# Prologue schedule of the bag-MLP kernel: load order on the SP queue, late W1 chunks, and one-hot encoding one tile at a time

A Trainium2 kernel in raw Bass, reviewed for correctness before it was run.

## The reference

~~~python
import numpy as np
import jax
import jax.numpy as jnp
def _softmax(x, axis=-1):
    return jax.nn.softmax(x, axis=axis)
def _gelu(x):
    return jax.nn.gelu(x, approximate=True)
def _silu(x):
    return jax.nn.silu(x)
def _sigmoid(x):
    return jax.nn.sigmoid(x)
def _layernorm(x, axis=-1, eps=1e-05):
    m = jnp.mean(x, axis=axis, keepdims=True)
    v = jnp.var(x, axis=axis, keepdims=True)
    return (x - m) / jnp.sqrt(v + eps)
def _scatter_add(tgt, idx, src, axis=0):
    return tgt.at[idx].add(src)
def _segment_sum(src, seg, n):
    return jax.ops.segment_sum(src, seg, n)
kernel_name = 'mk_rec_standalone_d1_rec_r8_5c6e7b'
def setup_inputs(seed: int=0):
    np.random.seed(seed)
    _w = jnp.asarray
    def _rec_inputs():
        import jax
        import jax.numpy as jnp
        _rk = jax.random.key(seed)
        r_x = jnp.stack([jax.random.randint(jax.random.fold_in(jax.random.fold_in(_rk, 1), 0), (2048,), 8, 4992, jnp.int32), jax.random.randint(jax.random.fold_in(jax.random.fold_in(_rk, 1), 1), (2048,), 138, 40001, jnp.int32), jax.random.randint(jax.random.fold_in(jax.random.fold_in(_rk, 1), 2), (2048,), 9, 39986, jnp.int32), jax.random.randint(jax.random.fold_in(jax.random.fold_in(_rk, 1), 3), (2048,), 140, 39909, jnp.int32), jax.random.randint(jax.random.fold_in(jax.random.fold_in(_rk, 1), 4), (2048,), 46, 39997, jnp.int32), jax.random.randint(jax.random.fold_in(jax.random.fold_in(_rk, 1), 5), (2048,), 73, 39997, jnp.int32), jax.random.randint(jax.random.fold_in(jax.random.fold_in(_rk, 1), 6), (2048,), 49, 39958, jnp.int32), jax.random.randint(jax.random.fold_in(jax.random.fold_in(_rk, 1), 7), (2048,), 4, 39877, jnp.int32), jax.random.randint(jax.random.fold_in(jax.random.fold_in(_rk, 1), 8), (2048,), 36, 39950, jnp.int32), jax.random.randint(jax.random.fold_in(jax.random.fold_in(_rk, 1), 9), (2048,), 10, 39885, jnp.int32), jax.random.randint(jax.random.fold_in(jax.random.fold_in(_rk, 1), 10), (2048,), 24, 39999, jnp.int32), jax.random.randint(jax.random.fold_in(jax.random.fold_in(_rk, 1), 11), (2048,), 47, 39985, jnp.int32), jax.random.randint(jax.random.fold_in(jax.random.fold_in(_rk, 1), 12), (2048,), 60, 39917, jnp.int32), jax.random.randint(jax.random.fold_in(jax.random.fold_in(_rk, 1), 13), (2048,), 60, 39998, jnp.int32), jax.random.randint(jax.random.fold_in(jax.random.fold_in(_rk, 1), 14), (2048,), 14, 39940, jnp.int32), jax.random.randint(jax.random.fold_in(jax.random.fold_in(_rk, 1), 15), (2048,), 71, 39977, jnp.int32), jax.random.randint(jax.random.fold_in(jax.random.fold_in(_rk, 1), 16), (2048,), 103, 39989, jnp.int32), jax.random.randint(jax.random.fold_in(jax.random.fold_in(_rk, 1), 17), (2048,), 2, 39995, jnp.int32), jax.random.randint(jax.random.fold_in(jax.random.fold_in(_rk, 1), 18), (2048,), 94, 39954, jnp.int32), jax.random.randint(jax.random.fold_in(jax.random.fold_in(_rk, 1), 19), (2048,), 70, 39990, jnp.int32), jax.random.randint(jax.random.fold_in(jax.random.fold_in(_rk, 1), 20), (2048,), 27, 39993, jnp.int32), jax.random.randint(jax.random.fold_in(jax.random.fold_in(_rk, 1), 21), (2048,), 0, 39970, jnp.int32), jax.random.randint(jax.random.fold_in(jax.random.fold_in(_rk, 1), 22), (2048,), 94, 40001, jnp.int32), jax.random.randint(jax.random.fold_in(jax.random.fold_in(_rk, 1), 23), (2048,), 17, 39986, jnp.int32), jax.random.randint(jax.random.fold_in(jax.random.fold_in(_rk, 1), 24), (2048,), 38, 39995, jnp.int32), jax.random.randint(jax.random.fold_in(jax.random.fold_in(_rk, 1), 25), (2048,), 7, 40001, jnp.int32), jax.random.randint(jax.random.fold_in(jax.random.fold_in(_rk, 1), 26), (2048,), 18, 39962, jnp.int32), jax.random.randint(jax.random.fold_in(jax.random.fold_in(_rk, 1), 27), (2048,), 20, 39979, jnp.int32), jax.random.randint(jax.random.fold_in(jax.random.fold_in(_rk, 1), 28), (2048,), 11, 4998, jnp.int32), jax.random.randint(jax.random.fold_in(jax.random.fold_in(_rk, 1), 29), (2048,), 49, 39977, jnp.int32), jax.random.randint(jax.random.fold_in(jax.random.fold_in(_rk, 1), 30), (2048,), 3, 4991, jnp.int32), jax.random.randint(jax.random.fold_in(jax.random.fold_in(_rk, 1), 31), (2048,), 12, 39945, jnp.int32), jax.random.randint(jax.random.fold_in(jax.random.fold_in(_rk, 1), 32), (2048,), 47, 4995, jnp.int32), jax.random.randint(jax.random.fold_in(jax.random.fold_in(_rk, 1), 33), (2048,), 14, 39985, jnp.int32), jax.random.randint(jax.random.fold_in(jax.random.fold_in(_rk, 1), 34), (2048,), 165, 39881, jnp.int32), jax.random.randint(jax.random.fold_in(jax.random.fold_in(_rk, 1), 35), (2048,), 73, 39988, jnp.int32), jax.random.randint(jax.random.fold_in(jax.random.fold_in(_rk, 1), 36), (2048,), 22, 39949, jnp.int32), jax.random.randint(jax.random.fold_in(jax.random.fold_in(_rk, 1), 37), (2048,), 22, 39997, jnp.int32), jax.random.randint(jax.random.fold_in(jax.random.fold_in(_rk, 1), 38), (2048,), 15, 39877, jnp.int32), jax.random.randint(jax.random.fold_in(jax.random.fold_in(_rk, 1), 39), (2048,), 1, 39991, jnp.int32), jax.random.randint(jax.random.fold_in(jax.random.fold_in(_rk, 1), 40), (2048,), 70, 39853, jnp.int32), jax.random.randint(jax.random.fold_in(jax.random.fold_in(_rk, 1), 41), (2048,), 11, 4999, jnp.int32), jax.random.randint(jax.random.fold_in(jax.random.fold_in(_rk, 1), 42), (2048,), 164, 39998, jnp.int32), jax.random.randint(jax.random.fold_in(jax.random.fold_in(_rk, 1), 43), (2048,), 67, 39857, jnp.int32), jax.random.randint(jax.random.fold_in(jax.random.fold_in(_rk, 1), 44), (2048,), 7, 39999, jnp.int32), jax.random.randint(jax.random.fold_in(jax.random.fold_in(_rk, 1), 45), (2048,), 61, 39929, jnp.int32), jax.random.randint(jax.random.fold_in(jax.random.fold_in(_rk, 1), 46), (2048,), 0, 39986, jnp.int32), jax.random.randint(jax.random.fold_in(jax.random.fold_in(_rk, 1), 47), (2048,), 15, 4999, jnp.int32), jax.random.randint(jax.random.fold_in(jax.random.fold_in(_rk, 1), 48), (2048,), 80, 4989, jnp.int32), jax.random.randint(jax.random.fold_in(jax.random.fold_in(_rk, 1), 49), (2048,), 69, 39999, jnp.int32), jax.random.randint(jax.random.fold_in(jax.random.fold_in(_rk, 1), 50), (2048,), 113, 39998, jnp.int32), jax.random.randint(jax.random.fold_in(jax.random.fold_in(_rk, 1), 51), (2048,), 110, 39911, jnp.int32), jax.random.randint(jax.random.fold_in(jax.random.fold_in(_rk, 1), 52), (2048,), 36, 39989, jnp.int32), jax.random.randint(jax.random.fold_in(jax.random.fold_in(_rk, 1), 53), (2048,), 24, 39998, jnp.int32), jax.random.randint(jax.random.fold_in(jax.random.fold_in(_rk, 1), 54), (2048,), 25, 39946, jnp.int32), jax.random.randint(jax.random.fold_in(jax.random.fold_in(_rk, 1), 55), (2048,), 50, 40001, jnp.int32), jax.random.randint(jax.random.fold_in(jax.random.fold_in(_rk, 1), 56), (2048,), 42, 39958, jnp.int32), jax.random.randint(jax.random.fold_in(jax.random.fold_in(_rk, 1), 57), (2048,), 45, 39978, jnp.int32), jax.random.randint(jax.random.fold_in(jax.random.fold_in(_rk, 1), 58), (2048,), 49, 39983, jnp.int32), jax.random.randint(jax.random.fold_in(jax.random.fold_in(_rk, 1), 59), (2048,), 28, 39996, jnp.int32), jax.random.randint(jax.random.fold_in(jax.random.fold_in(_rk, 1), 60), (2048,), 30, 5000, jnp.int32), jax.random.randint(jax.random.fold_in(jax.random.fold_in(_rk, 1), 61), (2048,), 28, 39947, jnp.int32), jax.random.randint(jax.random.fold_in(jax.random.fold_in(_rk, 1), 62), (2048,), 24, 39973, jnp.int32), jax.random.randint(jax.random.fold_in(jax.random.fold_in(_rk, 1), 63), (2048,), 5, 39983, jnp.int32), jax.random.randint(jax.random.fold_in(jax.random.fold_in(_rk, 1), 64), (2048,), 12, 39940, jnp.int32), jax.random.randint(jax.random.fold_in(jax.random.fold_in(_rk, 1), 65), (2048,), 72, 39998, jnp.int32), jax.random.randint(jax.random.fold_in(jax.random.fold_in(_rk, 1), 66), (2048,), 10, 39991, jnp.int32), jax.random.randint(jax.random.fold_in(jax.random.fold_in(_rk, 1), 67), (2048,), 5, 4993, jnp.int32), jax.random.randint(jax.random.fold_in(jax.random.fold_in(_rk, 1), 68), (2048,), 3, 39993, jnp.int32), jax.random.randint(jax.random.fold_in(jax.random.fold_in(_rk, 1), 69), (2048,), 9, 39966, jnp.int32), jax.random.randint(jax.random.fold_in(jax.random.fold_in(_rk, 1), 70), (2048,), 35, 39986, jnp.int32), jax.random.randint(jax.random.fold_in(jax.random.fold_in(_rk, 1), 71), (2048,), 0, 39997, jnp.int32), jax.random.randint(jax.random.fold_in(jax.random.fold_in(_rk, 1), 72), (2048,), 10, 39951, jnp.int32), jax.random.randint(jax.random.fold_in(jax.random.fold_in(_rk, 1), 73), (2048,), 3, 4988, jnp.int32), jax.random.randint(jax.random.fold_in(jax.random.fold_in(_rk, 1), 74), (2048,), 13, 39857, jnp.int32), jax.random.randint(jax.random.fold_in(jax.random.fold_in(_rk, 1), 75), (2048,), 40, 39921, jnp.int32), jax.random.randint(jax.random.fold_in(jax.random.fold_in(_rk, 1), 76), (2048,), 17, 39957, jnp.int32), jax.random.randint(jax.random.fold_in(jax.random.fold_in(_rk, 1), 77), (2048,), 19, 39996, jnp.int32), jax.random.randint(jax.random.fold_in(jax.random.fold_in(_rk, 1), 78), (2048,), 32, 4996, jnp.int32), jax.random.randint(jax.random.fold_in(jax.random.fold_in(_rk, 1), 79), (2048,), 32, 39930, jnp.int32), jax.random.randint(jax.random.fold_in(jax.random.fold_in(_rk, 1), 80), (2048,), 78, 39980, jnp.int32), jax.random.randint(jax.random.fold_in(jax.random.fold_in(_rk, 1), 81), (2048,), 7, 39921, jnp.int32), jax.random.randint(jax.random.fold_in(jax.random.fold_in(_rk, 1), 82), (2048,), 39, 39957, jnp.int32), jax.random.randint(jax.random.fold_in(jax.random.fold_in(_rk, 1), 83), (2048,), 29, 39953, jnp.int32), jax.random.randint(jax.random.fold_in(jax.random.fold_in(_rk, 1), 84), (2048,), 2, 39861, jnp.int32), jax.random.randint(jax.random.fold_in(jax.random.fold_in(_rk, 1), 85), (2048,), 33, 39916, jnp.int32), jax.random.randint(jax.random.fold_in(jax.random.fold_in(_rk, 1), 86), (2048,), 76, 39910, jnp.int32), jax.random.randint(jax.random.fold_in(jax.random.fold_in(_rk, 1), 87), (2048,), 9, 39828, jnp.int32), jax.random.randint(jax.random.fold_in(jax.random.fold_in(_rk, 1), 88), (2048,), 74, 4998, jnp.int32), jax.random.randint(jax.random.fold_in(jax.random.fold_in(_rk, 1), 89), (2048,), 30, 4991, jnp.int32), jax.random.randint(jax.random.fold_in(jax.random.fold_in(_rk, 1), 90), (2048,), 82, 39965, jnp.int32), jax.random.randint(jax.random.fold_in(jax.random.fold_in(_rk, 1), 91), (2048,), 19, 39979, jnp.int32), jax.random.randint(jax.random.fold_in(jax.random.fold_in(_rk, 1), 92), (2048,), 17, 39999, jnp.int32), jax.random.randint(jax.random.fold_in(jax.random.fold_in(_rk, 1), 93), (2048,), 5, 39971, jnp.int32), jax.random.randint(jax.random.fold_in(jax.random.fold_in(_rk, 1), 94), (2048,), 39, 39930, jnp.int32), jax.random.randint(jax.random.fold_in(jax.random.fold_in(_rk, 1), 95), (2048,), 10, 40001, jnp.int32), jax.random.randint(jax.random.fold_in(jax.random.fold_in(_rk, 1), 96), (2048,), 77, 39930, jnp.int32), jax.random.randint(jax.random.fold_in(jax.random.fold_in(_rk, 1), 97), (2048,), 88, 39930, jnp.int32), jax.random.randint(jax.random.fold_in(jax.random.fold_in(_rk, 1), 98), (2048,), 0, 39969, jnp.int32), jax.random.randint(jax.random.fold_in(jax.random.fold_in(_rk, 1), 99), (2048,), 3, 39988, jnp.int32)], axis=1)
        return r_x
    r_x = _rec_inputs()
    def _L0_rec_setup():
        import jax, jax.numpy as jnp
        import numpy as np
        B, M, N, D, C = (1024, 100, 5000, 256, 625)
        key = jax.random.key(seed)
        ks = jax.random.split(key, 5)
        x = jax.random.randint(ks[0], (B, M), 0, N + 1)
        s1 = 1.0 / np.sqrt(N).astype(np.float32)
        W1 = jax.random.uniform(ks[1], (D, N), minval=-s1, maxval=s1, dtype=jnp.float32)
        b1 = jax.random.uniform(ks[2], (D,), minval=-s1, maxval=s1, dtype=jnp.float32)
        s2 = 1.0 / np.sqrt(D).astype(np.float32)
        W2 = jax.random.uniform(ks[3], (C, D), minval=-s2, maxval=s2, dtype=jnp.float32)
        b2 = jax.random.uniform(ks[4], (C,), minval=-s2, maxval=s2, dtype=jnp.float32)
        return {'x': x, 'W1': W1, 'b1': b1, 'W2': W2, 'b2': b2}
    _L0_rec_all = _L0_rec_setup()
    _L0_rec_in = {k: v for k, v in _L0_rec_all.items() if k in ('W1', 'b1', 'W2', 'b2')}
    del _L0_rec_all
    return {'r_x': r_x, 'L0_rec_W1': _L0_rec_in['W1'], 'L0_rec_b1': _L0_rec_in['b1'], 'L0_rec_W2': _L0_rec_in['W2'], 'L0_rec_b2': _L0_rec_in['b2']}
def reference(r_x, L0_rec_W1, L0_rec_b1, L0_rec_W2, L0_rec_b2):
    import jax
    import jax.numpy as jnp
    def _L0_rec_ref(x, W1, b1, W2, b2):
        import jax, jax.numpy as jnp
        import numpy as np
        B, M, N, D, C = (1024, 100, 5000, 256, 625)
        b, n = (x.shape[0], W1.shape[1])
        bipr = jnp.zeros((b, n + 1), jnp.float32)
        bipr = bipr.at[jnp.arange(b)[:, None], x].set(1.0)
        bipr = bipr[:, :-1]
        h = bipr @ W1.T + b1
        return h @ W2.T + b2
    y = _L0_rec_ref(r_x, L0_rec_W1, L0_rec_b1, L0_rec_W2, L0_rec_b2)
    return y
_drawn_inputs = setup_inputs
def setup_inputs(seed=0):
    import zlib
    import numpy as np
    out = dict(_drawn_inputs(seed))
    spreads = {}
    factors = {}
    for name, (base, spread) in spreads.items():
        noise = np.random.default_rng([zlib.crc32(name.encode()), seed]).standard_normal(out[name].shape)
        drawn = base * np.exp(spread * noise) if base else spread * noise
        out[name] = jnp.asarray(drawn.astype(out[name].dtype))
    for name, factor in factors.items():
        out[name] = (out[name] * factor).astype(out[name].dtype)
    return out
~~~

## The kernel before

This version passed the check below.

~~~python
import concourse.bass as bass
from concourse import mybir
from contextlib import ExitStack
def bag_mlp_kernel(nc: bass.Bass, x_t: bass.AP, w1_t: bass.AP, b1: bass.AP, w2_t: bass.AP, b2: bass.AP,
                   out: bass.AP):
    fp32, f32r = mybir.dt.float32, mybir.dt.float32r
    i32, fp8 = mybir.dt.int32, mybir.dt.float8e4
    ALU = mybir.AluOpType
    ACT = mybir.ActivationFunctionType
    P = 128
    M, ROWS = x_t.shape
    N, D = w1_t.shape
    C = w2_t.shape[1]
    NT = ROWS // P
    KT = -(-N // P)
    TAIL = N - (KT - 1) * P
    DC = D // P
    DROPPED = N
    ONE_BITS = 0x42600000
    STEP_BITS = 0x0C000000
    LO_WORDS = P // 4
    HI_WORDS = KT // 4
    WORDS = LO_WORDS + HI_WORDS
    BANK = 512
    BR = BANK // KT
    GR = 2 * BR
    GROUPS = -(-P // GR)
    CUTS = [0, 10, 18, 26, 34, KT]
    WCH = 4
    NWCH = KT // WCH
    STAGES = 4
    PE_CH = 5
    CS = [0, (C + 1) // 2, C]
    HT_COL = 320
    ctx = ExitStack()
    with ctx:
        def sb(name, shape, dt):
            return ctx.enter_context(nc.sbuf_tensor(name, shape, dt))
        def sem(name):
            return ctx.enter_context(nc.semaphore(name))
        w1_parts = sb("w1_parts", [P, KT, 2, D], f32r)
        w1_stage = sb("w1_stage", [P, STAGES, WCH, D], fp32)
        hits = sb("hits", [P, 2, KT, P], f32r)
        onehot = sb("onehot", [P, 2, P, WORDS], i32)
        x_sb = sb("x_sb", [P, ROWS], i32)
        x_wrap = sb("x_wrap", [P, 2 * P], i32)
        lo_key = sb("lo_key", [P, 2 * P], i32)
        hi_key = sb("hi_key", [P, 2 * P], i32)
        lo_bits = sb("lo_bits", [P, 2 * P], i32)
        hi_bits = sb("hi_bits", [P, 2 * P], i32)
        w2_sb = sb("w2_sb", [P, DC, C], fp32)
        b1_sb = sb("b1_sb", [P, DC], fp32)
        b2_sb = sb("b2_sb", [P, C], fp32)
        ident = sb("ident", [P, P], fp32)
        ident_neg = sb("ident_neg", [P, P], f32r)
        h_high = sb("h_high", [P, D], fp32)
        h_sb = sb("h_sb", [P, D], fp32)
        ht_sb = sb("ht_sb", [P, DC, P], fp32)
        y_sb = sb("y_sb", [P, 2, C], fp32)
        counts = ctx.enter_context(nc.psum_tensor("counts", [P, 2, 2, BANK], fp32))
        h_ps = ctx.enter_context(nc.psum_tensor("h_ps", [P, 2, BANK], fp32))
        y_ps = ctx.enter_context(nc.psum_tensor("y_ps", [P, 2, BANK], fp32))
        x_landed = [sem("x_first_landed"), sem("x_rest_landed")]
        w_landed = [sem(f"w_landed{s}") for s in range(STAGES)]
        tail_zeroed = sem("tail_zeroed")
        small_landed = sem("small_landed")
        ident_made = sem("ident_made")
        w_high = sem("w_high")
        neg_made = sem("neg_made")
        low_summed = sem("low_summed")
        low_copied = sem("low_copied")
        low_ready = sem("low_ready")
        prep = sem("prep")
        onehot_ready = sem("onehot_ready")
        counted = sem("counted")
        hit_ready = sem("hit_ready")
        first_done = sem("first_done")
        high_copied = sem("high_copied")
        h_ready = sem("h_ready")
        ht_done = sem("ht_done")
        ht_ready = sem("ht_ready")
        y_done = sem("y_done")
        y_ready = sem("y_ready")
        stored = [sem("stored0"), sem("stored1")]
        onehot8 = onehot[:, :, :, :].bitcast(fp8)
        block = ctx.enter_context(nc.Block())
        @block.sync
        def _(sp):
            sp.dma_start(x_sb[0:M, 0:2 * P], x_t[:, 0:2 * P]).then_inc(x_landed[0], 16)
            for c in range(NWCH):
                s = c % STAGES
                if STAGES <= c < STAGES + PE_CH:
                    sp.wait_ge(low_summed, c - STAGES + 1)
                elif c >= STAGES + PE_CH:
                    sp.wait_ge(low_ready, c - STAGES - PE_CH + 1)
                k0 = c * WCH
                full = WCH if c < NWCH - 1 else WCH - 1
                src = w1_t[k0 * P:(k0 + full) * P, :].rearrange("(k p) d -> p k d", p=P)
                sp.dma_start(w1_stage[:, s, 0:full, :], src).then_inc(w_landed[s], 16)
                if c == NWCH - 1:
                    sp.wait_ge(tail_zeroed, 1)
                    sp.dma_start(w1_stage[0:TAIL, s, full, :], w1_t[(KT - 1) * P:N, :]).then_inc(w_landed[s], 16)
                if c == STAGES - 1:
                    sp.dma_start(x_sb[0:M, 2 * P:ROWS], x_t[:, 2 * P:ROWS]).then_inc(x_landed[1], 16)
                if c == NWCH - 3:
                    sp.dma_start(w2_sb[:, :, :], w2_t.rearrange("(c p) n -> p c n", p=P)).then_inc(small_landed, 16)
                    sp.dma_start(b1_sb[:, :], b1).then_inc(small_landed, 16)
                    sp.dma_start(b2_sb[:, :], b2.rearrange("(a n) -> a n", a=1).broadcast_to([P, C])).then_inc(small_landed, 16)
            with sp.Fori(0, NT // 2) as i:
                for s in range(2):
                    sp.wait_ge(y_ready, 2 * i + s + 1)
                    sp.dma_start(out[bass.ds((2 * i + s) * P, P), :], y_sb[:, s, :]).then_inc(stored[s], 16)
            for s in range(2):
                sp.wait_ge(stored[s], 16 * (NT // 2))
        @block.gpsimd
        def _(pool):
            nc.gpsimd.memset(ident[:, :], 0.0).then_inc(ident_made, 1)
            pool.wait_ge(ident_made, 1)
            nc.gpsimd.affine_select(out=ident[:, :], in_=ident[:, :], compare_op=ALU.not_equal, fill=1.0,
                                    base=0, pattern=[[-1, P]], channel_multiplier=1).then_inc(ident_made, 1)
            pool.wait_ge(low_ready, NWCH - STAGES - PE_CH)
            nc.gpsimd.memset(w1_stage[:, (NWCH - 1) % STAGES, WCH - 1, :], 0.0).then_inc(tail_zeroed, 1)
        def w_arrived(eng, c):
            eng.wait_ge(w_landed[c % STAGES], 16 * (c // STAGES + 1 + (c == NWCH - 1)))
        def low_ps(c):
            return y_ps[:, :, :] if c % 2 == 0 else counts[:, 1, :, :]
        @block.scalar
        def _(act):
            def split_high(c):
                w_arrived(act, c)
                nc.scalar.activation(w1_parts[:, c * WCH:(c + 1) * WCH, 0, :], w1_stage[:, c % STAGES, :, :],
                                     ACT.Copy).then_inc(w_high, 1)
            def copy_low(c):
                act.wait_ge(low_summed, c + 1)
                nc.scalar.activation(w1_parts[:, c * WCH:(c + 1) * WCH, 1, :].rearrange("p (b a) d -> p b a d", b=2),
                                     low_ps(c).rearrange("p b (a d) -> p b a d", d=D), ACT.Copy).then_inc(low_copied, 1)
            def make_hits(t, par, g):
                act.wait_ge(counted, t * GROUPS + g + 1)
                rows = min(GR, P - g * GR)
                if rows == GR:
                    src = counts[:, g % 2, :, 0:BR * KT].rearrange("p b (r k) -> p k b r", k=KT)
                    dst = hits[:, par, :, g * GR:(g + 1) * GR].rearrange("p k (b r) -> p k b r", b=2)
                else:
                    src = counts[:, g % 2, 0, 0:rows * KT].rearrange("p (r k) -> p k r", k=KT)
                    dst = hits[:, par, :, g * GR:P]
                nc.scalar.activation(dst, src, ACT.Sign).then_inc(hit_ready, 1)
            def copy_high(t, par):
                act.wait_ge(first_done, t + 1)
                act.wait_ge(h_ready, t)
                nc.scalar.activation(h_high[:, :], h_ps[:, par, 0:D], ACT.Copy).then_inc(high_copied, 1)
            def add_b1(t):
                act.wait_ge(ht_done, t + 1)
                for c in range(DC):
                    nc.scalar.activation(ht_sb[:, c, :], y_ps[:, c, HT_COL:HT_COL + P], ACT.Identity,
                                         bias=b1_sb[:, c:c + 1]).then_inc(ht_ready, 1)
            def tile(t, par):
                copy_high(t - 1, 1 - par)
                add_b1(t - 1)
                for g in range(GROUPS):
                    make_hits(t + 1, 1 - par, g)
            act.wait_ge(ident_made, 2)
            nc.scalar.activation(ident_neg[:, :], ident[:, :], ACT.Copy, scale=-1.0).then_inc(neg_made, 1)
            split_high(0)
            for c in range(1, NWCH - 1):
                split_high(c)
                if c - 1 < PE_CH:
                    copy_low(c - 1)
            for g in range(GROUPS):
                make_hits(0, 0, g)
            split_high(NWCH - 1)
            for g in range(GROUPS):
                make_hits(1, 1, g)
            act.wait_ge(small_landed, 48)
            with act.Fori(0, (NT - 2) // 2) as i:
                tile(2 * i + 1, 1)
                tile(2 * i + 2, 0)
            for t in range(NT - 2, NT):
                copy_high(t, t % 2)
                add_b1(t)
        @block.vector
        def _(dve):
            steps = 9
            def keys(pair):
                n = [0]
                def step(ins):
                    n[0] += 1
                    ins.then_inc(prep, 1)
                def sofar():
                    dve.wait_ge(prep, steps * pair + n[0])
                x = x_sb[0:M, bass.ds(pair * 2 * P, 2 * P)]
                step(nc.vector.tensor_scalar(x, x, -8192.0, 8191.0, ALU.max, ALU.min))
                sofar()
                step(nc.vector.tensor_scalar(x_wrap[0:M, :], x, 0.0, float(DROPPED + 1), ALU.is_lt, ALU.mult))
                sofar()
                step(nc.vector.scalar_tensor_tensor(x, x, 0.0, x_wrap[0:M, :], ALU.add, ALU.add))
                sofar()
                step(nc.vector.tensor_scalar(lo_bits[0:M, :], x, 26, STEP_BITS,
                                             ALU.logical_shift_left, ALU.bitwise_and))
                step(nc.vector.tensor_scalar(hi_bits[0:M, :], x, 19, STEP_BITS,
                                             ALU.logical_shift_left, ALU.bitwise_and))
                step(nc.vector.tensor_scalar(lo_key[0:M, :], x, P - 4, None, ALU.bitwise_and))
                step(nc.vector.tensor_scalar(hi_key[0:M, :], x, -4 * P, None, ALU.bitwise_and))
                sofar()
                step(nc.vector.tensor_scalar(lo_bits[0:M, :], lo_bits[0:M, :], ONE_BITS, None, ALU.bitwise_or))
                step(nc.vector.tensor_scalar(hi_bits[0:M, :], hi_bits[0:M, :], ONE_BITS, None, ALU.bitwise_or))
                sofar()
                assert n[0] == steps
            def encode(par, before=None, tiles=1):
                if before is not None:
                    dve.wait_ge(counted, before)
                half = slice(par * P, (par + tiles) * P)
                words = onehot[0:M, par:par + tiles, :, :].rearrange("p s r w -> p (s r) w")
                for w in range(WORDS):
                    lo = w < LO_WORDS
                    key, bits = (lo_key, lo_bits) if lo else (hi_key, hi_bits)
                    value = 4 * w if lo else 4 * P * (w - LO_WORDS)
                    last = nc.vector.scalar_tensor_tensor(words[:, :, w], key[0:M, half], float(value),
                                                          bits[0:M, half].bitcast(fp32), ALU.is_equal, ALU.mult)
                last.then_inc(onehot_ready, tiles)
            def split_low(c):
                w_arrived(dve, c)
                dve.wait_ge(w_high, c + 1)
                nc.vector.tensor_tensor(w1_parts[:, c * WCH:(c + 1) * WCH, 1, :], w1_stage[:, c % STAGES, :, :],
                                        w1_parts[:, c * WCH:(c + 1) * WCH, 0, :].bitcast(fp32),
                                        ALU.subtract).then_inc(low_ready, 1)
            def add_parts(t, par):
                dve.wait_ge(high_copied, t + 1)
                dve.wait_ge(ht_done, t)
                nc.vector.tensor_tensor(h_sb[:, :], h_ps[:, par, D:2 * D], h_high[:, :], ALU.add).then_inc(h_ready, 1)
            def add_b2(t, par, stores=None):
                if stores is not None:
                    dve.wait_ge(stored[par], stores)
                for c in range(2):
                    dve.wait_ge(y_done, 2 * t + c + 1)
                    last = nc.vector.tensor_tensor(y_sb[:, par, CS[c]:CS[c + 1]], y_ps[:, c, 0:CS[c + 1] - CS[c]],
                                                   b2_sb[:, CS[c]:CS[c + 1]], ALU.add)
                last.then_inc(y_ready, 1)
            dve.wait_ge(x_landed[0], 16)
            keys(0)
            encode(0, tiles=2)
            for c in range(PE_CH, NWCH - 1):
                split_low(c)
            dve.wait_ge(x_landed[1], 16)
            keys(1)
            split_low(NWCH - 1)
            encode(0, before=2 * GROUPS, tiles=2)
            dve.wait_ge(small_landed, 48)
            for t in range(2):
                add_parts(t, t)
                if t == 1:
                    keys(2)
                    encode(0, before=3 * GROUPS)
                add_b2(t, t)
            with dve.Fori(1, (NT - 4) // 2) as i:
                add_parts(2 * i, 0)
                encode(1, before=(2 * i + 2) * GROUPS)
                add_b2(2 * i, 0, stores=16 * i)
                add_parts(2 * i + 1, 1)
                keys(i + 2)
                encode(0, before=(2 * i + 3) * GROUPS)
                add_b2(2 * i + 1, 1, stores=16 * i)
            for t in range(NT - 4, NT):
                add_parts(t, t % 2)
                if t == NT - 4:
                    encode(1, before=(t + 2) * GROUPS)
                add_b2(t, t % 2, stores=16 * (t // 2))
        @block.tensor
        def _(pe):
            def count(par, g):
                for r in range(min(GR, P - g * GR)):
                    row = g * GR + r
                    at = r % BR * KT
                    last = nc.tensor.matmul(counts[:, g % 2, r // BR, at:at + KT], onehot8[0:M, par, row, 0:P],
                                            onehot8[0:M, par, row, P:P + KT], start=True, stop=True)
                last.then_inc(counted, 1)
            def counts_read(t, g):
                if g >= 2:
                    pe.wait_ge(hit_ready, t * GROUPS + g - 1)
            def first_layer(par, k0, k1):
                for k in range(k0, k1):
                    last = nc.tensor.matmul(h_ps[:, par, :], hits[:, par, k, :],
                                            w1_parts[:, k, :, :].rearrange("p a d -> p (a d)"),
                                            start=(k == 0), stop=(k == KT - 1))
                if k1 == KT:
                    last.then_inc(first_done, 1)
            def transposes(t):
                pe.wait_ge(h_ready, t + 1)
                if not isinstance(t, int) or t > 0:
                    pe.wait_ge(y_ready, t)
                for c in range(DC):
                    last = nc.tensor.transpose(y_ps[:, c, HT_COL:HT_COL + P], h_sb[:, c * P:(c + 1) * P], ident[:, :])
                last.then_inc(ht_done, 1)
            def second_layer(t, b):
                if b == 0:
                    pe.wait_ge(ht_ready, DC * (t + 1))
                for c in range(DC):
                    last = nc.tensor.matmul(y_ps[:, b, 0:CS[b + 1] - CS[b]], ht_sb[:, c, :],
                                            w2_sb[:, c, CS[b]:CS[b + 1]], start=(c == 0), stop=(c == DC - 1))
                last.then_inc(y_done, 1)
            def tile(t, par):
                pe.wait_ge(hit_ready, (t + 1) * GROUPS)
                pe.wait_ge(h_ready, t - 1)
                first_layer(par, CUTS[0], CUTS[1] - 1)
                pe.wait_ge(onehot_ready, t + 2)
                first_layer(par, CUTS[1] - 1, CUTS[1])
                transposes(t - 1)
                count(1 - par, 0)
                for g in range(1, GROUPS - 1):
                    counts_read(t + 1, g)
                    first_layer(par, CUTS[g], CUTS[g + 1])
                    count(1 - par, g)
                counts_read(t + 1, GROUPS - 1)
                second_layer(t - 1, 0)
                count(1 - par, GROUPS - 1)
                second_layer(t - 1, 1)
            pe.wait_ge(ident_made, 2)
            for c in range(PE_CH):
                w_arrived(pe, c)
                if c >= 2:
                    pe.wait_ge(low_copied, c - 1)
                k0, s, half = c * WCH, c % STAGES, WCH // 2
                for b in range(2):
                    nc.tensor.matmul(low_ps(c)[:, b, :], ident[:, :],
                                     w1_stage[:, s, b * half:(b + 1) * half, :].rearrange("p a d -> p (a d)"),
                                     start=True, stop=False)
                if c == 0:
                    pe.wait_ge(neg_made, 1)
                pe.wait_ge(w_high, c + 1)
                for b in range(2):
                    last = nc.tensor.matmul(low_ps(c)[:, b, :], ident_neg[:, :],
                                            w1_parts[:, k0 + b * half:k0 + (b + 1) * half, 0, :], start=False, stop=True)
                last.then_inc(low_summed, 1)
            pe.wait_ge(onehot_ready, 1)
            pe.wait_ge(low_copied, PE_CH)
            for g in range(GROUPS):
                counts_read(0, g)
                count(0, g)
            pe.wait_ge(hit_ready, GROUPS)
            for c in range(NWCH):
                if c >= PE_CH:
                    pe.wait_ge(low_ready, c - PE_CH + 1)
                first_layer(0, c * WCH, (c + 1) * WCH)
                if 1 <= c < GROUPS + 1:
                    counts_read(1, c - 1)
                    count(1, c - 1)
            with pe.Fori(0, (NT - 2) // 2) as i:
                tile(2 * i + 1, 1)
                tile(2 * i + 2, 0)
            t = NT - 1
            pe.wait_ge(hit_ready, NT * GROUPS)
            pe.wait_ge(h_ready, t - 1)
            first_layer(t % 2, 0, CUTS[1])
            transposes(t - 1)
            first_layer(t % 2, CUTS[1], CUTS[2])
            second_layer(t - 1, 0)
            second_layer(t - 1, 1)
            first_layer(t % 2, CUTS[2], KT)
            transposes(t)
            second_layer(t, 0)
            second_layer(t, 1)
def kernel(r_x, L0_rec_W1, L0_rec_b1, L0_rec_W2, L0_rec_b2):
    import numpy as np
    import concourse.bacc as bacc
    from concourse import mybir as mb
    from concourse.bass_utils import run_bass_kernel_spmd
    arrays = {
        "x_t": np.ascontiguousarray(np.asarray(r_x).T),
        "w1_t": np.ascontiguousarray(np.asarray(L0_rec_W1).T),
        "b1": np.ascontiguousarray(np.asarray(L0_rec_b1).reshape(-1, 128).T),
        "w2_t": np.ascontiguousarray(np.asarray(L0_rec_W2).T),
        "b2": np.ascontiguousarray(L0_rec_b2),
    }
    rows, width = arrays["x_t"].shape[1], arrays["w2_t"].shape[1]
    nc = bacc.Bacc("TRN2", target_bir_lowering=False, num_devices=1)
    args = [nc.dram_tensor(name, a.shape, mb.dt.from_np(a.dtype), kind="ExternalInput").ap()
            for name, a in arrays.items()]
    out = nc.dram_tensor("y", (rows, width), mb.dt.float32, kind="ExternalOutput").ap()
    bag_mlp_kernel(nc, *args, out)
    return run_bass_kernel_spmd(nc, [arrays], core_ids=[0]).results[0]["y"]
~~~

## The change

The change shortens the prologue in which W1 arrives and is split into high and low parts. The rest of `x_t` and the small operands (`w2_t`, `b1`, `b2`) take new places among the W1 chunk loads on the SP queue. The last two W1 chunks (from `LATE`) are split only after the first tile's hits are made. The one-hot words for tiles 2 and 3 are encoded separately, so the refill of each half of `onehot` waits for the count of its own tile.

~~~diff
--- before.py
+++ after.py
@@ -28,8 +28,9 @@
     CUTS = [0, 10, 18, 26, 34, KT]
     WCH = 4
     NWCH = KT // WCH
     STAGES = 4
+    LATE = NWCH - 2
     PE_CH = 5
     CS = [0, (C + 1) // 2, C]
     HT_COL = 320
     ctx = ExitStack()
@@ -99,14 +100,13 @@
                 sp.dma_start(w1_stage[:, s, 0:full, :], src).then_inc(w_landed[s], 16)
                 if c == NWCH - 1:
                     sp.wait_ge(tail_zeroed, 1)
                     sp.dma_start(w1_stage[0:TAIL, s, full, :], w1_t[(KT - 1) * P:N, :]).then_inc(w_landed[s], 16)
-                if c == STAGES - 1:
+                if c == STAGES + 1:
                     sp.dma_start(x_sb[0:M, 2 * P:ROWS], x_t[:, 2 * P:ROWS]).then_inc(x_landed[1], 16)
-                if c == NWCH - 3:
-                    sp.dma_start(w2_sb[:, :, :], w2_t.rearrange("(c p) n -> p c n", p=P)).then_inc(small_landed, 16)
-                    sp.dma_start(b1_sb[:, :], b1).then_inc(small_landed, 16)
-                    sp.dma_start(b2_sb[:, :], b2.rearrange("(a n) -> a n", a=1).broadcast_to([P, C])).then_inc(small_landed, 16)
+                sp.dma_start(w2_sb[:, :, :], w2_t.rearrange("(c p) n -> p c n", p=P)).then_inc(small_landed, 16)
+                sp.dma_start(b1_sb[:, :], b1).then_inc(small_landed, 16)
+                sp.dma_start(b2_sb[:, :], b2.rearrange("(a n) -> a n", a=1).broadcast_to([P, C])).then_inc(small_landed, 16)
             with sp.Fori(0, NT // 2) as i:
                 for s in range(2):
                     sp.wait_ge(y_ready, 2 * i + s + 1)
                     sp.dma_start(out[bass.ds((2 * i + s) * P, P), :], y_sb[:, s, :]).then_inc(stored[s], 16)
@@ -160,15 +160,16 @@
                     make_hits(t + 1, 1 - par, g)
             act.wait_ge(ident_made, 2)
             nc.scalar.activation(ident_neg[:, :], ident[:, :], ACT.Copy, scale=-1.0).then_inc(neg_made, 1)
             split_high(0)
-            for c in range(1, NWCH - 1):
+            for c in range(1, LATE):
                 split_high(c)
                 if c - 1 < PE_CH:
                     copy_low(c - 1)
             for g in range(GROUPS):
                 make_hits(0, 0, g)
-            split_high(NWCH - 1)
+            for c in range(LATE, NWCH):
+                split_high(c)
             for g in range(GROUPS):
                 make_hits(1, 1, g)
             act.wait_ge(small_landed, 48)
             with act.Fori(0, (NT - 2) // 2) as i:
@@ -237,20 +238,21 @@
                 last.then_inc(y_ready, 1)
             dve.wait_ge(x_landed[0], 16)
             keys(0)
             encode(0, tiles=2)
-            for c in range(PE_CH, NWCH - 1):
+            for c in range(PE_CH, LATE):
                 split_low(c)
             dve.wait_ge(x_landed[1], 16)
             keys(1)
-            split_low(NWCH - 1)
-            encode(0, before=2 * GROUPS, tiles=2)
+            for c in range(LATE, NWCH):
+                split_low(c)
+            encode(0, before=GROUPS)
             dve.wait_ge(small_landed, 48)
             for t in range(2):
                 add_parts(t, t)
                 if t == 1:
                     keys(2)
-                    encode(0, before=3 * GROUPS)
+                encode(1 - t, before=(t + 2) * GROUPS)
                 add_b2(t, t)
             with dve.Fori(1, (NT - 4) // 2) as i:
                 add_parts(2 * i, 0)
                 encode(1, before=(2 * i + 2) * GROUPS)
~~~

## The check

The check is the build for the chip, then a run in the instruction-level simulator with its race detector on. The run must end, and the outputs must be finite and agree with the reference within bounds. The ways it can end:

A. it passes
B. a data race: two accesses to the same memory (SBUF, PSUM or DRAM) that nothing orders, a PSUM bank conflict among them
C. a semaphore race: a wait that different increments can meet, or an increment or clear that is not ordered with a wait and can change what the wait sees
D. deadlock or hang: instructions wait on each other for ever, whether the build finds the cycle, the simulator stops, or the run times out
E. NaN or inf turns up in an output or on the way
F. wrong values: finite, but they differ from the reference by more than the check allows
G. a read of memory that was never written or still holds another tile's data, or an access out of bounds
H. the build refuses the kernel: no space, an operand or instruction that the hardware rules do not allow, or a check of the builder such as low-precision accumulation
I. the chip stops the program with an error

## The review, before the run

**Small-operand loads on SP.** This place deserves the least trust. The three loads used to sit under `if c == NWCH - 3:` and ran once. Now `sp.dma_start(w2_sb[:, :, :], ...)`, `sp.dma_start(b1_sb[:, :], b1)` and the `b2_sb` load stand at the indentation of the `if` lines, inside `for c in range(NWCH):` and under no condition.

They therefore run ten times. That is 30 DMAs, and `small_landed` climbs to 480. Both waits are still `wait_ge(small_landed, 48)`.

- Write against write: trip 0 and trip 1 both write all of `w2_sb`. Between them SP issues only the `b1_sb` and `b2_sb` loads and the next W1 chunk and waits for nothing, because the `low_summed` wait starts at `c = 4`. SP never waits on `small_landed`. The Trainium skill, "DMA: Bandwidth & Descriptors", says that a shared queue does not order two DMAs and that only the completion semaphore does. The same holds for `b1_sb` and `b2_sb`.
- Read against write: ACT reads `b1_sb`, DVE reads `b2_sb`, and PE reads `w2_sb` through `ht_ready`, all after a count of 48. Nothing orders these reads after the copies of trip 9.
- Semaphore: 48 no longer means one full set. By itself, a count of 48 could be filled by a mixture of increments from different trips.

The bytes rewritten are identical, so finished values would probably still be right, but the race detector looks at order and not at values. The write pair on `w2_sb` occurs in trips 0 and 1. The first wait on `small_landed` comes much later, after `make_hits(1, 1, g)` on ACT. The memory race should therefore be reported before any semaphore ambiguity.

**W1 staging.** Safe.
- SP refills a stage for `c = 4..8` after `low_summed >= c - 3`, and PE signals that only after `w_high >= c - 3`.
- Chunk 9 waits for `low_ready >= 1`, which is `split_low(5)` on the same stage 1.
- The memset of the tail waits for the same value.
- `w_landed[1]` ends at 64 (chunks 1, 5 and two DMAs for 9), as `w_arrived` expects.

**Late chunks.** No cycle.
- ACT splits 0..7, makes tile 0's hits, then splits 8 and 9.
- Tile 0's counts need `onehot_ready >= 1`, `low_copied >= 5` and, from `g = 2` on, `hit_ready >= g - 1`.
- DVE does `split_low` on 5, 6, 7, then `keys(1)`, then 8 and 9. That gives five `low_ready` increments, and PE's last wait is 9 - 5 + 1 = 5.

**Rest of x.** It is issued at `c == 5`, after `low_summed >= 2`. `keys(1)` waits for `x_landed[1]`, and nothing before that needs it. Safe.

**One-hot halves.**
- `encode(0, before=GROUPS)` overwrites half 0 after `counted >= 6`, all of tile 0, while PE may still read half 1 for tile 1. The halves are disjoint.
- In the loop, `t = 0` encodes half 1 for tile 3 after `counted >= 12`. `t = 1` runs `keys(2)` and encodes half 0 for tile 4 after 18.
- `onehot_ready` goes 2, 3, 4, 5, and PE's `wait_ge(onehot_ready, t + 2)` in `tile(1)`, `tile(2)`, `tile(3)` asks for 3, 4, 5.
- `encode(1, ...)` reads the `keys(1)` words before `keys(2)` replaces them: the `prep` waits inside `keys(2)` stand between.
- `prep` keeps its nine increments per pair.

**Ordering with the main loop.** `add_parts(0)` needs `first_done >= 1`. PE's `tile(1)` needs `onehot_ready >= 3`, which DVE gives before `add_parts(0)`. `encode(1, before=12)` needs counts that PE made before `tile(1)`. No deadlock.

**PSUM, shapes, dtypes.** The bank users and their waits are untouched by the change, and it brings no new operand shape.

**Chances.** A 0.03, B 0.69, C 0.23, D 0.01, E 0.005, F 0.01, G 0.015, H 0.005, I 0.005

Forecast: B.

## The result

The version failed with a data race.

~~~text
RaceCondition: Single-core race (core 0)
WRITE(w2_sb) without proper synchronization with prior op WRITE(w2_sb) that updates small_landed to 16, but this WRITE only waited on small_landed >= 0. Both are SDMA packets (numbered per (queue, engine) ring, over the whole run, in the order their producers registered them): prior is packets on HWDGE queue of SP (qSPDynamicHW) engines 0,1,2,3,4,5,6,7,8,9,10,11,12,13,14,15 (#2 on engine 0); current is packets on HWDGE queue of SP (qSPDynamicHW) engines 0,1,2,3,4,5,6,7,8,9,10,11,12,13,14,15 (#6 on engine 0): same ring (engine 0), but no packet from #2 up to (not including) #6 carries DMB or WB [cut]
Prior Instruction I-54 :  SP DMACopy out=[dt.float32@w2_sb_set:[[1250, 128], [625, 2], [1, 625]]] in=[dt.float32@w2_t_set:[[625, 128], [80000, 2], [1, 625]]] queue=qSPDynamicHW mode=Copy oob_is_err=True cce_op=AluOpType.bypass single_packet=False ant_dge_precooked=True  update:S[small_landed]+=16
Current Instruction I-58 :  SP DMACopy out=[dt.float32@w2_sb_set:[[1250, 128], [625, 2], [1, 625]]] in=[dt.float32@w2_t_set:[[625, 128], [80000, 2], [1, 625]]] queue=qSPDynamicHW mode=Copy oob_is_err=True cce_op=AluOpType.bypass single_packet=False ant_dge_precooked=True  update:S[small_landed]+=16
~~~

## The repair

A later version passed the same check. Against the failing version:

~~~diff
--- before.py
+++ after.py
@@ -103,9 +103,9 @@
                     sp.dma_start(w1_stage[0:TAIL, s, full, :], w1_t[(KT - 1) * P:N, :]).then_inc(w_landed[s], 16)
                 if c == STAGES + 1:
                     sp.dma_start(x_sb[0:M, 2 * P:ROWS], x_t[:, 2 * P:ROWS]).then_inc(x_landed[1], 16)
-                sp.dma_start(w2_sb[:, :, :], w2_t.rearrange("(c p) n -> p c n", p=P)).then_inc(small_landed, 16)
-                sp.dma_start(b1_sb[:, :], b1).then_inc(small_landed, 16)
-                sp.dma_start(b2_sb[:, :], b2.rearrange("(a n) -> a n", a=1).broadcast_to([P, C])).then_inc(small_landed, 16)
+            sp.dma_start(w2_sb[:, :, :], w2_t.rearrange("(c p) n -> p c n", p=P)).then_inc(small_landed, 16)
+            sp.dma_start(b1_sb[:, :], b1).then_inc(small_landed, 16)
+            sp.dma_start(b2_sb[:, :], b2.rearrange("(a n) -> a n", a=1).broadcast_to([P, C])).then_inc(small_landed, 16)
             with sp.Fori(0, NT // 2) as i:
                 for s in range(2):
                     sp.wait_ge(y_ready, 2 * i + s + 1)
~~~

## Why

The diff takes the three small loads out of `if c == NWCH - 3:`. It leaves them one step too deep for a single issue: inside `for c in range(NWCH):`, under no condition. KT is 40, so NWCH is 10. The earlier version issued each load once, in trip 7. The failing version issues each ten times, which makes 30 DMAs and a final `small_landed` of 30 × 16 = 480.

The lines are:

`sp.dma_start(w2_sb[:, :, :], w2_t.rearrange("(c p) n -> p c n", p=P)).then_inc(small_landed, 16)`

and the `b1_sb` and `b2_sb` loads below it.

**How the message comes about.** SP's DMAs up to the pair, counted from 0:
- #0 is the first part of x.
- #1 is W1 chunk 0.
- #2 is `w2_sb`, #3 is `b1_sb` and #4 is `b2_sb`, all in trip 0.
- #5 is W1 chunk 1.
- #6 is `w2_sb` in trip 1.

These are the tool's "#2 on engine 0" and "#6 on engine 0". The distance from I-54 to I-58 is also four DMAs. "updates small_landed to 16" agrees too, because the first increment of that semaphore is the `w2_sb` load of trip 0.

Both writes cover the whole of `w2_sb`. SP issues no wait between them: its first `wait_ge` in the loop is at c = 4, on `low_summed`. SP never waits on `small_landed`, hence "only waited on small_landed >= 0". Both DMAs use the same ring. The tool does not take that as order, since "no packet from #2 up to (not including) #6 carries DMB or WB". The Trainium skill, "DMA: Bandwidth & Descriptors", says the same: a shared queue does not order two DMAs, and the completion semaphore does.

**The repair.** It dedents the three `dma_start` lines out of the `for` loop. Each buffer is now written once, so the pair of writes no longer exists. `small_landed` ends at 3 × 16 = 48, so `act.wait_ge(small_landed, 48)` and `dve.wait_ge(small_landed, 48)` again mean that all three have landed. This cures the fault rather than silencing the check.

The loads now come after the last W1 chunk. ACT and DVE split chunk 9 before they wait on `small_landed`, so this closes no cycle, and the repaired version passed.

`LATE`, the move of the second x load to `c == STAGES + 1`, and the split `encode` calls have nothing to do with the fault. The repair leaves them as they are and the check passes.

**Not settled.** The run shows only the first pair. Three further faults follow from the code but no run shows them:
- the same race on `b1_sb` and `b2_sb`;
- reads of all three buffers against later copies;
- a wait for 48 that no longer shows by itself that `b1_sb` or `b2_sb` is complete.

## On a chip

The reported pair writes the same bytes from an unchanged input, so by the code that overlap alone should leave right values. The shared count proves less than before: the Trainium skill, "DMA: Bandwidth & Descriptors", reports that early completions of a later DMA can fill a wait while an earlier one on the same semaphore has not landed, so a wait for 48 no longer shows by itself that `b1_sb` or `b2_sb` is complete. Here ACT and DVE also wait for W1 chunk 9, which SP issues after nine full sets, before they wait on `small_landed`, so a stale read is not shown to be likely. No chip run is shown; the nine extra sets would also add about 8.6 MB of writes to the prologue.

## The review in hindsight

The review was right in letter, buffer and trips. The deciding step was to read the indentation in the diff: the loads "stand at the indentation of the `if` lines, inside `for c in range(NWCH):` and under no condition". It then multiplied out to 30 DMAs and a count of 480 against waits of 48.

It also had to choose between B and C, since 48 no longer means one full set. It placed the write pair in trips 0 and 1 and noted that SP's first wait comes at `c = 4`, while the waits on `small_landed` stand much later. That order matches the report, which names `w2_sb` against `w2_sb`.

The places it closed as safe (W1 staging, late chunks, one-hot halves) were left unchanged by the repair and passed the check. No fault shows in them.

## What to carry to other kernels

When a diff moves a DMA out of an `if` that sits in a loop, read the indentation of the new line and count how many times it now runs. Then compare increments × trips with every wait on its semaphore: 480 against 48 shows the fault before any run. Two DMAs on SP's queue that write overlapping bytes of one buffer are not ordered by that shared queue, even when they write the same values, so such a second load needs a wait from which the first one's completion follows, or must not be issued.
